# A change to a kernel

A Trainium2 kernel in raw Bass. Each change is traced through the code before it is run; then its result is given, and at the end why.

## The inputs

From the reference program:

~~~python
kernel_name = 'mk_decoder_preln_d1_seqx_r4_b1fb13'
~~~

The reference program's inputs, by name, type and shape:

~~~text
x: float32 [16, 128, 512]
ctx_2048: float32 [16, 128, 512]
mask_BxS2_ik0: int32 [16, 128]
L0_attn_Wqkv: float32 [512, 1536]
L0_attn_bqkv: float32 [1536]
L0_attn_Wo: float32 [512, 512]
L0_attn_bo: float32 [512]
L0_xattn_Wq: float32 [512, 512]
L0_xattn_bq: float32 [512]
L0_xattn_Wk: float32 [512, 512]
L0_xattn_bk: float32 [512]
L0_xattn_Wv: float32 [512, 512]
L0_xattn_bv: float32 [512]
L0_xattn_Wo: float32 [512, 512]
L0_xattn_bo: float32 [512]
L0_xattn_ln_gamma: float32 [512]
L0_xattn_ln_beta: float32 [512]
L0_xattn_residual_scale: float32 []
L0_ffn_gate_weight: float32 [64, 512]
L0_ffn_Wg: float32 [64, 352, 512]
L0_ffn_Wu: float32 [64, 352, 512]
L0_ffn_Wd: float32 [64, 512, 352]
L0_ffn_Sg: float32 [704, 512]
L0_ffn_Su: float32 [704, 512]
L0_ffn_Sd: float32 [512, 704]
~~~

## The kernel

This version passes the check below. Parts that the changes do not touch are left out, as marked.

~~~python
import concourse.bass as bass
from concourse import mybir
import math
from contextlib import ExitStack
F32 = mybir.dt.float32
F32R = mybir.dt.float32r
BF16 = mybir.dt.bfloat16
F16 = mybir.dt.float16
I32 = mybir.dt.int32
U32 = mybir.dt.uint32
ALU = mybir.AluOpType
ACT = mybir.ActivationFunctionType
AX = mybir.AxisListType.X
P = 128
BATCH, SEQ, H = 16, 128, 512
T = BATCH * SEQ
KC = H // P
# ... lines 18 to 22 left out
E, TOPK, GROUPS, TOPG = 64, 6, 8, 3
GSIZE = E // GROUPS
CAP = 192
SLOTS = E * CAP
# ... lines 27 to 32 left out
def matmul3(pe, out, a, b, first, last):
    (ah, al), (bh, bl) = a, b
    pe.matmul(out, al, bh, start=first, stop=False)
    pe.matmul(out, ah, bl, start=False, stop=False)
    return pe.matmul(out, ah, bh, start=False, stop=last)
def transpose4(pe, bank, src, ident):
    for c in range(KC):
        ins = pe.transpose(bank[:, c * P:(c + 1) * P], src[:, c * P:(c + 1) * P], ident)
# ... lines 41 to 56 left out
        self.eng, self.sem, self.n = eng, sem, 0
# ... lines 58 to 68 left out
def self_uses():
    proj = [("qk", 0, i) for i in range(2 * KC)] + [("v", 0)]
    ex = [[("x", t) for t in range(b, 2 * XQ, 2)] for b in range(2)]
    for t in range(BATCH):
        one, two = self_extra(t)
        proj += [one] if one else []
# ... lines 75 to 87 left out
def self_phase(nc, x_in, pieces, bqkv, bo, out_x, stage, ident, kept, ctx_in, bk, bq, ahead_pieces, early):
    with ExitStack() as ctx:
# ... lines 90 to 94 left out
        def sem(name):
            sems.append(nc.alloc_semaphore("s_" + name))
            return sems[-1]
        def ring(make, name, n, *a):
            return [make(f"{name}{b}", *a) for b in range(n)]
        proj_use, ex_use = self_uses()
        W = XQ * P
        wi = kept["wqk"]
        wv = kept["wv"]
# ... lines 104 to 112 left out
        x_sb = kept["v"][0:3]
        xn = kept["v"][3:5]
# ... lines 115 to 117 left out
        xT = kept["xT"]
        qkT = kept["qkT"]
        cx_sb = kept["x"]
# ... lines 121 to 151 left out
        s_pj = sem("projection_in_psum")
# ... lines 153 to 190 left out
        def bank_of(use):
            return proj_use[use] % 2
        def filled(use):
            return proj_use[use] + 1
        def emptied(use):
            return proj_use[use] // 2 + 1
# ... lines 197 to 288 left out
        def _(pool):
# ... lines 290 to 299 left out
            chain.link(pool.tensor_scalar(bias_qk[:, 0:KC], bias_qk[:, 0:KC], SCALE, None, ALU.mult))
# ... lines 301 to 310 left out
            def attn_lo(t):
                pool.wait_ge(s_ah, t + 1)
                if t:
                    pool.wait_ge(s_pj, filled(("o", t - 1)))
# ... lines 315 to 337 left out
            for t in range(BATCH):
# ... lines 339 to 353 left out
                if t == 13:
                    pool.wait_ge(s_bk, 32)
                    pool.tensor_scalar(kept["bias_q"][:], kept["bias_q"][:], SCALE, None, ALU.mult).then_inc(s_bqs, 1)
# ... lines 357 to 360 left out
        def _(act):
# ... lines 362 to 365 left out
            act.dma_start(kept["bias_k"][:], bk.rearrange("(c p) -> p c", p=P),
                          allow_slow_non_contiguous=True).then_inc(s_bk, 16)
            act.dma_start(kept["bias_q"][:], bq.rearrange("(c p) -> p c", p=P),
                          allow_slow_non_contiguous=True).then_inc(s_bk, 16)
            def ctx_hi(m):
                act.wait_ge(s_kv[KC + m % 2], 16 * (m // 2 + 1))
                act.wait_ge(s_pj, filled(("v", 3 * XQ - 1) if m < XQ else ("cv", XQ - 1)))
# ... lines 373 to 376 left out
            def cross_x_hi(m):
                act.wait_ge(s_cxt, m + 1)
                act.wait_ge(s_pj, filled(("v", BATCH - 1)))
                act.activation(xT[1][0][:, :, m * P:(m + 1) * P], ex[(m + 1) % 2][:].rearrange("p (k s) -> p k s", k=KC),
                               ACT.Copy).then_inc(s_cxh, 1)
            def kv_hi(n):
                hi, _ = cross_weight(n)
                act.wait_ge(s_kv[n % KC], 16 * (n // KC + 1))
                act.wait_ge(s_pj, filled(("qk", QUADS - 1, 2 * KC - 1) if n < 2 * KC else ("v", BATCH - 1)))
                act.activation(hi, stage[:, n % KC, :], ACT.Copy).then_inc(s_kh, 1)
            def unit_out(use):
# ... lines 388 to 391 left out
                act.wait_ge(s_pj, filled(use))
                if kind == "ck":
                    act.wait_ge(s_sc, 3 * XQ)
                    act.activation(qkT[0][:, i, :], pj[bank_of(use)][:], ACT.Identity,
                                   bias=kept["bias_k"][:, i:i + 1]).then_inc(s_pr[bank_of(use)], 1)
                elif kind == "cq":
                    act.wait_ge(s_sc, BATCH)
                    act.activation(qkT[1][:, i, :], pj[bank_of(use)][:], ACT.Identity, bias=kept["bias_q"][:, i:i + 1],
                                   scale=SCALE).then_inc(s_pr[bank_of(use)], 1)
                else:
                    act.wait_ge(s_xt, BATCH)
                    act.activation(kept["v"][i][:], pj[bank_of(use)][:], ACT.Copy).then_inc(s_pr[bank_of(use)], 1)
# ... lines 404 to 411 left out
            def qk_out(q, i):
                use = ("qk", q, i)
                act.wait_ge(s_pj, filled(use))
                if q >= 2:
                    act.wait_ge(s_sc, XQ * (q - 1))
                act.activation(qkT[q % 2][:, i, :], pj[bank_of(use)][:], ACT.Identity, bias=bias_qk[:, i:i + 1],
# ... lines 418 to 433 left out
            def attn_hi(t):
                act.wait_ge(s_er[0], exchanged(0, ("pv", t)))
                if t:
                    act.wait_ge(s_pj, filled(("o", t - 1)))
# ... lines 438 to 452 left out
            for t in range(BATCH):
                one, two = self_extra(t)
# ... lines 455 to 458 left out
                if one:
                    unit_out(one)
# ... lines 461 to 505 left out
        def _(dve):
# ... lines 507 to 517 left out
            def normed(t):
# ... lines 519 to 521 left out
                dve.tensor_scalar(xn[t % 2][:], x_sb[t % 3][:], mv[t % 2][:, 0:1], rstd[t % 2][:, 0:1], ALU.subtract,
                                  ALU.mult).then_inc(s_xn, 1)
# ... lines 524 to 537 left out
            def v_out(t):
                use = ("v", t)
                dve.wait_ge(s_pj, filled(use))
# ... lines 541 to 570 left out
            def attn_out(t):
# ... lines 572 to 575 left out
                dve.tensor_tensor(attn[:], ex[0][:], rb[:], ALU.mult).then_inc(s_er[0], 1)
            def output(t):
                use = ("o", t)
                dve.wait_ge(s_pj, filled(use))
# ... lines 580 to 637 left out
        def _(pe):
# ... lines 639 to 652 left out
            def project_qk(q, i):
# ... lines 654 to 659 left out
                ins.then_inc(s_pj, 1)
            def project_v(t):
# ... lines 662 to 667 left out
                ins.then_inc(s_pj, 1)
            def unit(use):
# ... lines 670 to 692 left out
                ins.then_inc(s_pj, 1)
            def project_out(t):
# ... lines 695 to 699 left out
                ins.then_inc(s_pj, 1)
            def scores(t):
# ... lines 702 to 707 left out
                for c in range(KC):
                    for j in range(HPC):
                        r = slice(j * HD, (j + 1) * HD)
                        ins = pe.matmul(sc[j][:, c * P:(c + 1) * P], qkT[q % 2][r, c, toks], qkT[q % 2][r, KC + c, toks],
# ... lines 712 to 748 left out
            for t in range(BATCH):
                q, r = divmod(t, XQ)
                more = q + 1 < QUADS
                if more and r == 0:
                    for b in range(2):
                        last = XQ * (q + 2) - 2 + b
                        pe.wait_ge(s_er[ex_of(last)], exchanged(ex_of(last), ("x", last)))
                one, two = self_extra(t)
                scores(t)
                if one:
                    unit(one)
# ... lines 760 to 785 left out
CROSS_GROUPS = ((0, 1), (1, 3), (3, 5), (5, 7), (7, 9), (9, 11), (11, 13), (13, 15), (15, 16))
PAIR = 2
# ... lines 788 to 801 left out
def cross_context(t):
    q, r = divmod(t, XQ)
    if q + 2 >= QUADS:
        return []
# ... lines 806 to 812 stand in the diff
    for t in range(BATCH + 2):
        units = cross_units(t)
        proj += units[0:2]
        ex[1] += [("rb", t - 1)] if 1 <= t <= BATCH else []
# ... lines 817 to 826 left out
def cross_phase(nc, x_in, ctx_in, pieces, vecs, out_x, stage, kept, early, route, ident):
    with ExitStack() as ctx:
# ... lines 829 to 833 left out
        def sem(name):
            sems.append(nc.alloc_semaphore("c_" + name))
            return sems[-1]
        def ring(make, name, n, *a):
            return [make(f"{name}{b}", *a) for b in range(n)]
        proj_use, ex_use = cross_uses()
        W = XQ * P
        NG = len(CROSS_GROUPS)
        VR, XR = 6, 4
        wk = [w[:, :, 0:H] for w in kept["wqk"]]
        wv = [w[:, :, H:2 * H] for w in kept["wqk"]]
        wq = kept["wv"]
        wo = [sb("wo_hi", [P, KC, H], F32R), sb("wo_lo", [P, KC, H], F32R)]
        gate = [sb("gate_hi", [P, KC, E], F32R), sb("gate_lo", [P, KC, E], F32R)]
        bias_q = kept["bias_q"]
        bias_k = kept["bias_k"]
# ... lines 850 to 867 left out
        iota_cap = sb("iota_cap", [P, CAP], F16)
# ... lines 869 to 871 left out
        token = sb("token", [P, BATCH])
        tbase = sb("tbase", [E, BATCH])
        x_sb = kept["x"]
        stats = ring(sb, "stats", XR, [P, 6])
        mv = ring(sb, "mv", XR, [P, 2])
        rstd = ring(sb, "rstd", XR, [P, 1])
        nmr = ring(sb, "nmr", XR, [P, 1])
        ctx_sb = [kept["qkT"][1][:, KC + b, :] for b in range(2)]
# ... lines 880 to 885 stand in the diff
        rb = sb("rb", [P, H])
        attn = sb("attn", [P, H])
        aT = [sb("aT_hi", [P, KC, P], F32R), sb("aT_lo", [P, KC, P], F32R)]
        xb = [kept["qkT"][1][:, KC + 2 + b, :] for b in range(2)]
# ... lines 890 to 898 left out
        N1 = PAIR * TOPK * E
        counted = stage[:, 0:3, :].rearrange("p a b -> p (a b)")[:, 0:N1]
        onehot = [stage[:, 0:3, :].rearrange("p a b -> p (a b)")[:, N1 + b * N1 // 2:N1 + (b + 1) * N1 // 2].bitcast(F16)
                  for b in range(2)]
        entry = sb("entry", [P, PAIR * TOPK, CAP], F16)
# ... lines 904 to 907 left out
        prob = ring(sb, "prob", 2, [P, PAIR, E])
        gmax = sb("gmax", [P, PAIR, GROUPS])
        gtop = sb("gtop", [P, PAIR, 8])
        gidx = sb("gidx", [P, PAIR, 8], U32)
        gidf = sb("gidf", [P, PAIR, 8])
        gone = sb("gone", [P, PAIR, TOPG, GROUPS])
        gmask = sb("gmask", [P, PAIR, GROUPS])
        top = sb("top", [P, PAIR, 8])
        tidx = sb("tidx", [P, PAIR, 8], U32)
        tidf = sb("tidf", [P, PAIR, 8])
        chosen = sb("chosen", [P, PAIR + 1, E], BF16)
        posn = sb("posn", [P, PAIR, E])
        count = sb("count", [P, E])
        posk = sb("posk", [P, PAIR * TOPK])
        posm = sb("posm", [P, PAIR * TOPK])
        slotf = sb("slotf", [P, PAIR * TOPK])
        lmax = sb("lmax", [E, PAIR])
        lpos = sb("lpos", [E, PAIR])
# ... lines 926 to 942 left out
        s_pj = sem("projection_in_psum")
# ... lines 944 to 950 left out
        s_var3, s_rstd3, s_xf = sem("x3_var_ready"), sem("x3_rstd_ready"), sem("xf_ready")
        s_st, s_stf = ring(sem, "x3_stored", 2), ring(sem, "xf_stored", 2)
        s_ft, s_fh, s_fl = sem("xfT_in_psum"), sem("xfT_hi_ready"), sem("xfT_lo_ready")
        s_lg, s_lm = sem("logits_in_psum"), sem("logit_max_ready")
# ... lines 955 to 960 stand in the diff
            t, k, _, m = pieces[n][1]
            hi, lo = (wo, gate)[t]
            return (hi[:, k, :], lo[:, k, :]), m
        def bank_of(use):
            return proj_use[use] % 2
        def filled(use):
            return proj_use[use] + 1
        def emptied(use):
            return proj_use[use] // 2 + 1
        def exchanged(b, use):
            return ex_use[b][use] + 1
        def group_of(t):
            return [g for g, (a, b) in enumerate(CROSS_GROUPS) if a <= t < b][0]
        def context_count(m):
            return m - 2 * XQ + 1
        before = STAGES
# ... lines 977 to 1032 left out
        def _(pool):
# ... lines 1034 to 1037 left out
            def inv_std(m):
# ... lines 1039 to 1041 left out
                pool.tensor_scalar(nmr[m % XR][:], mv[m % XR][:, 0:1], rstd[m % XR][:, 0:1], -1.0, ALU.mult,
                                   ALU.mult).then_inc(s_rstd, 1)
            def context_lo(m):
                cols = slice(m % XQ * P, (m % XQ + 1) * P)
                pool.wait_ge(s_ch, context_count(m))
                pool.wait_ge(s_pj, filled(("v", m - XQ)))
# ... lines 1048 to 1055 left out
                pool.tensor_tensor(fac[:], fac[:], minus_half[:], ALU.pow).then_inc(s_fac, 1)
            def final_rstd(t):
                pool.wait_ge(s_var3, t + 1)
                if t:
                    pool.wait_ge(s_xf, t)
# ... lines 1061 to 1076 stand in the diff
                                      compare_op=ALU.not_equal, fill=1.0 + PROB_EPS, base=0, channel_multiplier=0))
                lk(pool.memset(pick[:, 0, KC:HD], 1.0))
                lk(pool.memset(spread[:], 0.0))
                lk(pool.affine_select(out=spread[:], in_=spread[:], pattern=[[-1, KC], [-HD, HPC], [0, HD]],
                                      compare_op=ALU.not_equal, fill=1.0, base=0, channel_multiplier=1))
# ... lines 1082 to 1091 left out
                lk(pool.affine_select(out=diag_pos[:], in_=diag_pos[:], pattern=[[1, P]],
                                      compare_op=ALU.is_equal, fill=0.0, base=0, channel_multiplier=-1))
                lk(pool.memset(chosen[:, PAIR, :], 0.0))
# ... lines 1095 to 1097 left out
                lk(pool.iota(iota_cap[:], pattern=[[1, CAP]], base=0, channel_multiplier=0,
                             allow_small_or_imprecise_dtypes=True))
                lk(pool.iota(token[:], pattern=[[P, BATCH]], base=0, channel_multiplier=1,
# ... lines 1101 to 1105 left out
                lk(pool.tensor_tensor(rs[:], rs[:], rs[:], ALU.mult))
# ... lines 1107 to 1109 left out
            for t in range(BATCH):
                if t >= 2:
                    final_rstd(t - 2)
                if t >= 1:
                    residual(t - 1)
                for m in cross_context(t):
# ... lines 1116 to 1132 stand in the diff
                (hi, _), m = split_piece(n)
                if n < KC:
                    act.wait_ge(early["wo"], 16 * KC)
                else:
                    act.wait_ge(s_stage[n % STAGES], 16)
                act.activation(hi, stage[:, n % STAGES, 0:m], ACT.Copy).then_inc(s_hi, 1)
            def context_hi(m):
                cols = slice(m % XQ * P, (m % XQ + 1) * P)
                act.wait_ge(s_c[m % 2], 16 * ((m - 2 * XQ) // 2 + 1))
                act.wait_ge(s_pj, filled(("v", m - XQ)))
                act.activation(cT[0][:, :, cols], ctx_sb[m % 2].rearrange("p (k s) -> p k s", k=KC),
                               ACT.Copy).then_inc(s_ch, 1)
            def x_hi(m):
                cols = slice(m % XQ * P, (m % XQ + 1) * P)
                act.wait_ge(s_xt, m - XQ + 1)
                if m >= 2 * XQ:
                    act.wait_ge(s_pj, filled(("q", m // XQ - 1, KC - 1)))
# ... lines 1150 to 1160 left out
            def values_out(use):
                t = use[1]
                act.wait_ge(s_pj, filled(use))
# ... lines 1164 to 1166 left out
            def unit_out(use):
# ... lines 1168 to 1171 left out
                act.wait_ge(s_pj, filled(use))
# ... lines 1173 to 1188 left out
            def attn_hi(t):
                if t < 0:
                    act.wait_ge(s_bvb, 1)
                else:
                    act.wait_ge(s_er[0], exchanged(0, ("pv", t)))
                    act.wait_ge(s_pj, filled(("o", t - 1)))
# ... lines 1195 to 1200 left out
            def route_exp(t):
# ... lines 1202 to 1205 left out
                act.activation(prob[g % 2][:, t - CROSS_GROUPS[g][0], :], ex[0][:, 0:E], ACT.Exp, bias=lneg[:, t:t + 1],
# ... lines 1207 to 1213 left out
            for t in range(BATCH):
                units = cross_units(t)
                fresh = cross_fresh(t)
                late = [u for u in (cross_units(t - 1)[2:3] if t else []) if u[0] == "q" and u[2] == 0]
# ... lines 1218 to 1223 left out
                for u in late:
# ... lines 1225 to 1258 left out
        def _(dve):
# ... lines 1260 to 1271 left out
            def small_constants():
                dve.wait_ge(s_mask, 16)
                link(dve.tensor_scalar(attend[:], imask[:], 0.5, None, ALU.is_gt))
                dve.tensor_scalar(not_bias[:], attend[:], 1.0, CLIP, ALU.subtract, ALU.mult).then_inc(s_att, 1)
            def delta_eps():
                dve.wait_ge(s_const, 1)
                link(dve.reciprocal(eps_rs[:], rs[:]))
                link(dve.tensor_scalar(eps_rs[:], eps_rs[:], LN_EPS, None, ALU.mult))
# ... lines 1280 to 1304 left out
            def attn_out(t):
# ... lines 1306 to 1308 left out
                dve.tensor_tensor(attn[:], ex[0][:], rb[:], ALU.mult).then_inc(s_er[0], 1)
            def values_bias():
                use = ("o", -1)
                dve.wait_ge(s_const, 1)
                dve.wait_ge(s_pj, filled(use))
                dve.tensor_tensor(bias_out[:], pj[bank_of(use)][:], bias_out[:], ALU.add).then_inc(s_pr[bank_of(use)], 1)
                dve.wait_ge(s_pr[bank_of(use)], emptied(use))
            def output(t):
                use = ("o", t)
                dve.wait_ge(s_pj, filled(use))
# ... lines 1319 to 1323 left out
            def delta(t):
                dve.wait_ge(s_fac, t + 1)
                link(dve.scalar_tensor_tensor(dlt, dlt, mv2[:, 0:1], gamma[:], ALU.subtract, ALU.mult))
# ... lines 1327 to 1329 left out
                dve.scalar_tensor_tensor(x3[t % 2][:], dlt, fac[:, 0:1], xb[t % 2], ALU.mult, ALU.add).then_inc(s_x3, 1)
# ... lines 1331 to 1341 left out
            def rank_experts(g):
                a, b = CROSS_GROUPS[g]
# ... lines 1344 to 1348 left out
                link(dve.tensor_tensor(pr, pr, lsum[:, a:b].unsqueeze(2).broadcast_to([P, n, E]), ALU.mult))
# ... lines 1350 to 1359 left out
                for i in range(n):
                    ins = dve.tensor_tensor(gone[:, i, :, :], iota8[:].unsqueeze(1).broadcast_to([P, TOPG, GROUPS]),
                                            gidf[:, i, 0:TOPG].unsqueeze(2).broadcast_to([P, TOPG, GROUPS]), ALU.is_equal)
# ... lines 1363 to 1366 left out
                link(dve.tensor_tensor(grouped, grouped, gmask[:, 0:n, :].rearrange("p t g -> p (t g)").unsqueeze(2)
                                       .broadcast_to([P, n * GROUPS, GSIZE]), ALU.mult))
            def choose_experts(g):
                a, b = CROSS_GROUPS[g]
                n = b - a
                pr = prob[g % 2]
                hot = onehot[g % 2]
# ... lines 1374 to 1383 left out
                dve.tensor_copy(route["weight"][:, a * TOPK:b * TOPK].rearrange("p (t k) -> p t k", k=TOPK),
                                top[:, 0:n, 0:TOPK])
                if g >= 2:
                    dve.wait_ge(s_tab, g - 1)
                for i in range(n):
                    ins = dve.tensor_tensor(hot[:, i * TOPK * E:(i + 1) * TOPK * E].rearrange("p (k e) -> p k e", k=TOPK),
                                            iota64[:].unsqueeze(1).broadcast_to([P, TOPK, E]),
                                            tidf[:, i, 0:TOPK].unsqueeze(2).broadcast_to([P, TOPK, E]), ALU.is_equal)
                link(ins)
                with nc.allow_low_precision(reason="zeros and a single one are summed"):
                    for i in range(n):
                        ins = dve.tensor_reduce(chosen[:, PAIR - n + i, :], onehot[g % 2][:, i * TOPK * E:(i + 1) * TOPK * E
                                                                                          ].rearrange("p (k e) -> p e k", k=TOPK),
                                                AX, ALU.add)
                    ins.then_inc(s_choice, 1)
            def place_tokens(g):
                a, b = CROSS_GROUPS[g]
                n = b - a
                cols = slice(a * TOPK, b * TOPK)
                m = slice(0, n * TOPK)
# ... lines 1404 to 1407 left out
                dve.tensor_tensor(count[:], sc[0][:, 0, n * E:(n + 1) * E], count[:], ALU.add).then_inc(s_posr, 1)
                for i in range(n):
                    part = slice(i * TOPK * E, (i + 1) * TOPK * E)
                    ins = dve.tensor_tensor(counted[:, part].rearrange("p (k e) -> p k e", k=TOPK),
# ... lines 1412 to 1423 stand in the diff
                                         float(CAP), posm[:, m].rearrange("p (t k) -> p t k", k=TOPK), ALU.mult, ALU.add)
                link(dve.tensor_reduce(lnew[:], lpos[:, 0:n], AX, ALU.max))
                dve.tensor_copy(route["slot"][:, cols], slotf[:, m])
                dve.tensor_tensor(last_tok[:], last_tok[:], lnew[:], ALU.max)
            def enter_names(g):
                dve.wait_ge(s_tab, g + 1)
                dve.tensor_tensor(route["table"][:, 0:CAP], sc[1][0:E, 0, 0:CAP], route["table"][:, 0:CAP],
                                  ALU.add).then_inc(s_tabr, 1)
# ... lines 1432 to 1436 left out
            for t in range(BATCH):
                fresh = cross_fresh(t)
                choosing, placing, entering = ([g for g in range(NG) if group_steps(g)[s] == t] for s in range(3))
# ... lines 1440 to 1470 left out
                for g in entering:
                    enter_names(g)
# ... lines 1473 to 1477 left out
                    choose_experts(g)
                row_sums(t)
            one, two, three = range(NG - 3, NG)
            delta(BATCH - 2)
# ... lines 1482 to 1487 stand in the diff
            route_max(BATCH - 2)
            rank_experts(two)
# ... lines 1490 to 1503 stand in the diff
        def _(pe):
            def fill(use):
                if emptied(use) > 1:
                    pe.wait_ge(s_pr[bank_of(use)], emptied(use) - 1)
# ... lines 1508 to 1512 left out
            def unit(use):
# ... lines 1514 to 1532 left out
                ins.then_inc(s_pj, 1)
# ... lines 1534 to 1536 left out
            def scores(t):
# ... lines 1538 to 1545 left out
                placed, entered = ([g for g in range(NG) if group_steps(g)[s] < t] for s in (1, 2))
                if placed:
                    pe.wait_ge(s_posr, len(placed))
                if entered:
                    pe.wait_ge(s_tabr, len(entered))
# ... lines 1551 to 1580 left out
            def project_out(t):
# ... lines 1582 to 1586 left out
                ins.then_inc(s_pj, 1)
# ... lines 1588 to 1597 left out
            def positions(t, g):
                a, b = CROSS_GROUPS[g]
                n = b - a
                pe.wait_ge(s_choice, g + 1)
                if t < BATCH:
                    pe.wait_ge(s_clip, 2 * t + 1)
                elif g:
                    pe.wait_ge(s_posr, g)
                out = sc[0][:, 1, :]
                for i in range(n):
                    pe.matmul(out[0:E, i * P:(i + 1) * P], chosen[:, PAIR - n + i, :], diag_pos[:], start=True, stop=True)
                out = sc[0][:, 0, :]
                pe.matmul(out[:, 0:(n + 1) * E], before_me[:], chosen[:, PAIR - n:PAIR + 1, :].rearrange("p t e -> p (t e)"),
                          start=True, stop=False)
                for i in range(n):
                    ins = pe.matmul(out[:, (i + 1) * E:(n + 1) * E].rearrange("p (t e) -> p t e", e=E), all_ones[:],
                                    chosen[:, PAIR - n + i, :].unsqueeze(1).broadcast_to([P, n - i, E]), start=False,
                                    stop=i == n - 1)
                ins.then_inc(s_pos, 1)
# ... lines 1617 to 1631 stand in the diff
                fresh = cross_fresh(t)
                scores(t)
                if t >= 1:
                    widen(t - 1)
                for u in units[0:1]:
                    unit(u)
                for g in range(NG):
                    if group_steps(g)[1] == t:
                        positions(t, g)
# ... lines 1641 to 1644 left out
                for g in range(NG):
                    if group_steps(g)[2] == t:
                        table_part(t, g)
# ... lines 1648 to 1662 left out
                if t == 2:
                    pe.wait_ge(s_const, 1)
                sums(t)
                attend_v(t)
# ... lines 1667 to 1679 stand in the diff
M, MCH = 352, ((0, 128), (128, 128), (256, 96))
REST = CAP - P
XP = ((1, 0, 0, 128), (2, 1, 0, 64), (3, 1, 64, 64), (3, 0, 0, 128))
XPN = len(XP)
COLS = LANES * CAP // P
# ... lines 1685 to 1688 left out
class Pair:
# ... lines 1690 to 1693 left out
    def last(self):
# ... lines 1695 to 1699 left out
def expert_phase(nc, wg_in, wu_in, wd_in, xf, table, y_out, ident, shared_in, shared_raw, shared_loaded):
    turns = E // 2
    with ExitStack() as ctx:
# ... lines 1703 to 1707 left out
        def sem(name):
            sems.append(nc.alloc_semaphore("e_" + name))
            return sems[-1]
        def two(make, name, *a):
            return [make(f"{name}{b}", *a) for b in range(2)]
        names = sb("names", [P, E * CAP // P], U32)
# ... lines 1714 to 1723 left out
        h_raw = [two(sb, f"h_raw{p}_", [P, 3, CAP]) for p in range(2)]
# ... lines 1725 to 1727 left out
        low = two(sb, "low", [P, 2, CAP])
        total = sb("total", [P, 3, 2, CAP])
# ... lines 1730 to 1758 left out
        def before(g, b, n):
            if isinstance(g.n, int) and 2 * g.n + b < n:
                return None
            if n == 1:
                return (g, 0) if b == 1 else (g.last(), 1)
            return (g.last(), b)
        @block.sync
        def _(sp):
            def load_gu(g, b, first):
                if not first:
# ... lines 1769 to 1772 left out
            def load_d(g, b, first):
                if not first:
                    sp.wait_ge(s_dr, g.n - 1)
                row = (2 * g.n + b) * M
                raw, loaded = raw_d[g.odd][b], s_ld[g.odd][b]
                sp.dma_start(raw[:, 0:2, :], wd_in[bass.ds(row, 2 * P), :].rearrange("(c p) n -> p c n", p=P)
                             ).then_inc(loaded, 16)
                sp.dma_start(raw[0:96, 2, :], wd_in[bass.ds(row + 2 * P, 96), :]).then_inc(loaded, 16)
            def store_main(g, b):
                e = 2 * g.n + b
                sp.wait_ge(s_ym, e + 1)
                sp.dma_start(y_out[bass.ds(e * CAP, P), :], y_main[b][:]).then_inc(s_stm[b], 16)
            def store_rest(g):
                sp.wait_ge(s_yr, g.n + 1)
                for b in range(2):
                    sp.dma_start(y_out[bass.ds((2 * g.n + b) * CAP + P, REST), :], y_rest[b * REST:(b + 1) * REST, :]
# ... lines 1789 to 1797 left out
            def turn(g, first, last):
                if not last:
                    if not first:
                        load_gu(g.next(), 0, False)
                    load_gu(g.next(), 1, False)
                if not first:
                    store_main(g.last(), 0)
                if not last:
                    for b in range(2):
                        load_d(g.next(), b, first)
                if not first:
                    store_main(g.last(), 1)
                    store_rest(g.last())
# ... lines 1811 to 1822 left out
        def _(pool):
            def gather(g, part):
# ... lines 1825 to 1830 left out
                if not isinstance(n, int):
                    pool.tensor_tensor(carry[:], xones[:], xones[:], ALU.mult)
# ... lines 1833 to 1870 left out
        def _(act):
# ... lines 1872 to 1890 left out
            def low_part(g, b, c):
                n, m = MCH[c][1], (b + c) % 2
                act.wait_ge(s_gu, 3 * (2 * g.n + b) + c + 1)
                act.activation(low[m][0:n], gu[m][0:n, :, CAP:2 * CAP], ACT.Copy).then_inc(s_low, 1)
# ... lines 1895 to 1910 left out
            def half(g, b, last):
                f = before(g, b, 2)
                if f is not None:
                    main_out(*f)
                if b == 0:
                    x_hi(g, 1)
# ... lines 1917 to 1933 stand in the diff
                hidden_hi(g, b, 2)
            gu_hi(pair(0), 0, 0)
            gu_hi(pair(0), 0, 1)
            x_hi(pair(0), 0)
# ... lines 1938 to 1948 left out
        def _(dve):
# ... lines 1950 to 1957 left out
            def sums(g, b, c):
                n, m = MCH[c][1], (b + c) % 2
                dve.wait_ge(s_low, 3 * (2 * g.n + b) + c + 1)
                dve.tensor_tensor(total[0:n, c], gu[m][0:n, :, 0:CAP], low[m][0:n], ALU.add).then_inc(s_sum, 1)
            def hidden(g, b, c):
                n, e = MCH[c][1], 2 * g.n + b
                h = h_raw[g.odd][b][0:n, c, :]
                dve.wait_ge(s_silu, 3 * e + c + 1)
                dve.tensor_tensor(h, total[0:n, c, 1, :], h, ALU.mult).then_inc(s_mul, 1)
# ... lines 1967 to 1978 left out
            def half(g, b, first, last):
                if b == 1 and not first:
                    rest_out(g.last())
                if b == 0:
                    x_lo(g, 1)
                elif not last:
                    x_lo(g.next(), 0)
                more = not (last and b == 1)
                sums(g, b, 0)
                if more:
                    gu_lo(*nxt(g, b), 0)
                hidden(g, b, 0)
                sums(g, b, 1)
                if more:
# ... lines 1993 to 2000 stand in the diff
            dve.tensor_copy(by_pair[:, :, 0], turned[0][:, :, 0])
            dve.tensor_copy(by_pair[0:REST, :, 1], turned[1][0:REST, :, 0])
            dve.tensor_copy(by_pair[REST:P, :, 1], turned[1][REST:P, :, 1])
            dve.tensor_copy(by_pair[:, :, 2], turned[2][:, :, 1]).then_inc(s_names, 1)
# ... lines 2005 to 2017 left out
        def _(pe):
# ... lines 2019 to 2026 left out
            def gate_up(g, b):
# ... lines 2028 to 2030 left out
                toks = slice(b * CAP, (b + 1) * CAP)
                for c, (m, n) in enumerate(MCH):
                    if not (isinstance(g.n, int) and 3 * e + c < 2):
                        pe.wait_ge(s_sum, 3 * e + c - 1)
                    for w, bank in ((wg, gu[(b + c) % 2][:, 0]), (wu, gu[(b + c) % 2][:, 1])):
                        for k in range(KC):
                            pe.matmul(bank[0:n, 0:2 * CAP], w[b][0][:, k, m:m + n], xT[:, :, k, toks], start=k == 0,
                                      stop=False)
                            ins = pe.matmul(bank[0:n, 0:CAP], w[b][1][:, k, m:m + n], xT[:, 0, k, toks], start=False,
# ... lines 2040 to 2052 left out
            def down_rest(g):
# ... lines 2054 to 2058 left out
                for c, (_, n) in enumerate(MCH):
                    for b in range(2):
                        ins = pe.matmul(dn_rest[b * REST:(b + 1) * REST, :], h_raw[g.odd][b][0:n, c, P:CAP],
# ... lines 2062 to 2068 left out
            def turn(g, first, last):
                gate_up(g, 0)
                if not first:
                    down_main(g.last(), 1)
                    down_rest(g.last())
                if not last:
                    turn_tokens(g.next(), 0, 2)
                gate_up(g, 1)
                if not last:
# ... lines 2078 to 2086 left out
def shared_phase(nc, raw, loaded, xf, x3, y_in, out, weight, slot, ident):
    quads = BATCH // QT
    with ExitStack() as ctx:
# ... lines 2090 to 2094 left out
        def sem(name):
            sems.append(nc.alloc_semaphore("h_" + name))
            return sems[-1]
# ... lines 2098 to 2106 left out
        yk = two(sb, "yk", [P, TOPK * H])
        acc = two(sb, "acc", [P, H])
        o_sb = two(sb, "o", [P, H])
        idx = two(sb, "idx", [P, TOPK], U32)
        w_t = two(sb, "w_t", [P, TOPK])
# ... lines 2112 to 2122 left out
        s_yk = [[sem(f"rows_gathered{b}_{k}") for k in range(TOPK)] for b in range(2)]
# ... lines 2124 to 2138 left out
        per_tile = 1 + TOPK
        @block.sync
        def _(sp):
            def load_xf(q):
                sp.dma_start(xf_sb[:], xf[bass.ds(q * QT * P, QT * P), :].rearrange("(t p) h -> p t h", p=P)).then_inc(s_xf, 16)
            def load_x3(q, t, first):
                b = t % 2
                if not first:
# ... lines 2147 to 2155 left out
            def turn(q, last):
                if not last:
                    sp.wait_ge(s_t, QT * (q + 1))
                    load_xf(q + 1)
                for t in range(QT):
                    store(q, t)
                    if not (last and t >= QT - 2):
# ... lines 2163 to 2170 left out
        def _(pool):
            pool.memset(ones[:], 1.0).then_inc(s_ones, 1)
            pool.wait_ge(s_ones, 1)
            def gather(q, t, first):
                b = t % 2
                n = q * (QT // 2) + t // 2
                if not first:
                    pool.wait_ge(s_acc[b], TOPK * n)
                pool.tensor_copy(idx[b][:], slot[:, bass.ds((q * QT + t) * TOPK, TOPK)]).then_inc(s_idx[b], 1)
                pool.wait_ge(s_idx[b], n + 1)
                if not isinstance(q, int):
                    pool.tensor_tensor(carry[b][:], ones[:], ones[:], ALU.mult)
                for k in range(TOPK):
# ... lines 2184 to 2192 left out
        def _(act):
# ... lines 2194 to 2205 left out
            def turn(q, last):
# ... lines 2207 to 2212 left out
                if not last:
# ... lines 2214 to 2222 left out
        def _(dve):
# ... lines 2224 to 2234 left out
            def routed(q, t, ks):
                b = t % 2
                n = q * (QT // 2) + t // 2
                if ks[0] == 0:
                    dve.wait_ge(s_x3[b], 16 * (n + 1))
                    dve.tensor_copy(w_t[b][:], weight[:, bass.ds((q * QT + t) * TOPK, TOPK)]).then_inc(s_wt[b], 1)
                    dve.wait_ge(s_wt[b], n + 1)
                for k in ks:
                    dve.wait_ge(s_yk[b][k], 16 * (n + 1))
                    dve.scalar_tensor_tensor(acc[b][:], yk[b][:, k * H:(k + 1) * H], w_t[b][:, k:k + 1], acc[b][:],
                                             ALU.mult, ALU.add).then_inc(s_acc[b], 1)
                    dve.wait_ge(s_acc[b], TOPK * n + k + 1)
            def finish(q, t, first):
# ... lines 2248 to 2250 left out
                if not first:
                    dve.wait_ge(s_st[b], 16 * n)
                dve.tensor_tensor(o_sb[b][:], dn[b][:], acc[b][:], ALU.add).then_inc(s_o[b], 1)
            def turn(q, first, last):
                for c, (_, n) in enumerate(SCH):
                    dve.wait_ge(s_silu, len(SCH) * q + c + 1)
                    if not (first and c < 2):
                        dve.wait_ge(s_hl, len(SCH) * q + c - 1)
                    dve.tensor_tensor(h_raw[c % 2][0:n, :], up[c % 2][0:n, :], act_g[c % 2][0:n, :], ALU.mult).then_inc(s_mul, 1)
                    if c >= 1:
                        hidden_lo(q, c - 1, first)
                    if 1 <= c <= 4 and not first:
                        early = (c - 1) // 2
                        routed(q, early, range(3 * ((c - 1) % 2), 3 * ((c - 1) % 2) + 3))
                hidden_lo(q, len(SCH) - 1, first)
                if not last:
                    x_lo(q + 1)
                for t in range(QT):
                    if t >= 2 or first:
                        routed(q, t, range(TOPK))
                    finish(q, t, first and t < 2)
            def hidden_lo(q, c, first):
# ... lines 2273 to 2284 left out
        def _(pe):
            def turn_tokens(q, first):
# ... lines 2287 to 2292 left out
            def hidden(q, first):
                pe.wait_ge(s_tl, QT * (q + 1))
                for c, (m, n) in enumerate(SCH):
                    if not (first and c < 2):
                        pe.wait_ge(s_mul, len(SCH) * q + c - 1)
                    for w, bank in ((sg, gt[c % 2]), (su, up[c % 2])):
                        for k in range(KC):
                            ins = matmul3(pe, bank[0:n, :], (w[0][:, k, m:m + n], w[1][:, k, m:m + n]),
                                          (xT[0][:, k, :], xT[1][:, k, :]), k == 0, k == KC - 1)
                    ins.then_inc(s_gu, 1)
            def down(q, first):
                pe.wait_ge(s_hl, len(SCH) * (q + 1))
                for t in range(QT):
                    if not (first and t < 2):
# ... lines 2307 to 2314 left out
            def turn(q, first, last):
                hidden(q, first)
                if not last:
                    turn_tokens(q + 1, False)
                if first:
                    pe.wait_ge(s_wl, len(pieces))
                down(q, first)
# ... lines 2322 to 2345 left out
def build(nc, a, out):
    with ExitStack() as ctx:
        ident = ctx.enter_context(nc.sbuf_tensor("ident", [P, P], F32))
        weight = ctx.enter_context(nc.sbuf_tensor("weight", [P, BATCH * TOPK], F32))
        slot = ctx.enter_context(nc.sbuf_tensor("slot", [P, BATCH * TOPK], U32))
# ... lines 2351 to 2353 left out
        table = ctx.enter_context(nc.sbuf_tensor("table", [E, CAP + P - REST], F32))
# ... lines 2355 to 2361 left out
        with ExitStack() as attention:
# ... lines 2363 to 2365 left out
            kept = dict(wqk=[sb("wqk_hi", [P, KC, 2 * H], F32R), sb("wqk_lo", [P, KC, 2 * H], F32R)],
                        wv=[sb("wv_hi", [P, KC, H], F32R), sb("wv_lo", [P, KC, H], F32R)],
                        xT=[[sb(f"xT{b}_hi", [P, KC, XQ * P], F32R), sb(f"xT{b}_lo", [P, KC, XQ * P], F32R)] for b in range(2)],
                        qkT=[sb(f"qkT{b}", [P, 2 * KC, XQ * P]) for b in range(2)],
                        v=[sb(f"v{i}", [P, H]) for i in range(5)], x=[sb(f"x{i}", [P, H]) for i in range(XQ)],
                        bias_k=sb("bias_k", [P, KC]), bias_q=sb("bias_q", [P, KC]))
            self_phase(nc, a['x'], self_pieces, a['L0_attn_bqkv'], a['L0_attn_bo'], x1, stage, ident, kept,
                       a['ctx_2048'], a[n + 'bk'], a[n + 'bq'], ahead_pieces, early)
            cross_phase(nc, x1, a['ctx_2048'], cross_pieces,
                        [a[n + k] for k in ('bq', 'bk', 'bv', 'bo', 'ln_gamma', 'ln_beta', 'residual_scale')], x3,
                        stage, kept, early, dict(mask=a['mask_BxS2_ik0'], xf=xf, table=table, weight=weight, slot=slot),
                        ident)
        shared_loaded = nc.alloc_semaphore("shared_weights_loaded")
        with ExitStack() as kept:
            shared_raw = [kept.enter_context(nc.sbuf_tensor(name, shape, F32)) for name, shape in
# ... lines 2381 to 2399 left out
~~~

## The check

Each version is built for the chip and then run in the instruction-level simulator with its race detector on. The run must end, and the outputs must be finite and agree with the reference within bounds. A version can fail by a data race, a semaphore race, a deadlock, NaN or inf, wrong values, a read of memory that it has not written, or a refusal by the build. The simulator fills memory that was never written with NaN and refuses most reads of bytes that still belong to an earlier tile.

## Change 1, to the kernel above

~~~diff
--- before.py
+++ after.py
@@ -806,7 +806,7 @@
     return [XQ * (q + 2) + s for s in ((), (), (0, 1), (2, 3))[r]]
 def group_steps(g):
     last = CROSS_GROUPS[g][1] - 1
-    return last + 3, last + 4, last + 5
+    return last + 3, last + 4, last + 6
 def cross_uses():
     proj = []
     ex = [[], []]
@@ -880,6 +880,8 @@
         cT, xT = kept["xT"]
         qT = kept["qkT"][1][:, 0:KC, :]
         kT = [kept["qkT"][0][:, b * KC:(b + 1) * KC, :] for b in range(2)]
+        late_entry = kept["qkT"][0][:, 0:KC, :].rearrange("p k n -> p (k n)")[:, 0:(PAIR + 1) * TOPK * CAP // 2].bitcast(
+            F16).rearrange("p (k s) -> p k s", s=CAP)
         v_sb = kept["v"] + [sb("v5", [P, H])]
         prT = sb("prT", [P, HPC, KC, P])
         rinv = sb("rinv", [P, P])
@@ -955,6 +957,7 @@
         s_choice, s_pos, s_posr = sem("choice_ready"), sem("positions_in_psum"), sem("positions_read")
         s_bo, s_bvb = sem("bias_out_ready"), sem("bias_v_spread")
         s_posk, s_entry = sem("slots_of_tokens_ready"), sem("table_entries_ready")
+        s_late = sem("late_entries_ready")
         s_tab, s_tabr = sem("table_part_in_psum"), sem("table_part_read")
         s_dve, s_pool = sem("dve_step"), sem("pool_step")
         def split_piece(n):
@@ -1061,16 +1064,16 @@
                 lk(pool.tensor_tensor(rstd3[:], mv3[:, 1:2], eps[:], ALU.add))
                 lk(pool.tensor_tensor(rstd3[:], rstd3[:], minus_half[:], ALU.pow))
                 pool.tensor_scalar(nmr3[:], mv3[:, 0:1], rstd3[:, 0:1], -1.0, ALU.mult, ALU.mult).then_inc(s_rstd3, 1)
-            def table_entries(g):
+            def table_entries(g, i):
                 a, b = CROSS_GROUPS[g]
                 pool.wait_ge(s_posk, g + 1)
                 if g:
                     pool.wait_ge(s_tab, g)
-                for i in range(b - a):
-                    for k in range(i * TOPK, (i + 1) * TOPK):
-                        ins = pool.tensor_scalar(entry[:, k, :], iota_cap[:], posk[:, k:k + 1], token[:, a + i:a + i + 1],
-                                                 ALU.is_equal, ALU.mult)
-                ins.then_inc(s_entry, 1)
+                for k in range(i * TOPK, (i + 1) * TOPK):
+                    ins = pool.tensor_scalar(entry[:, k, :], iota_cap[:], posk[:, k:k + 1], token[:, a + i:a + i + 1],
+                                             ALU.is_equal, ALU.mult)
+                if i == b - a - 1:
+                    ins.then_inc(s_entry, 1)
             def constants():
                 lk(pool.memset(pick[:], 0.0))
                 lk(pool.affine_select(out=pick[:], in_=pick[:], pattern=[[-1, KC], [1, HD]],
@@ -1116,17 +1119,18 @@
                     context_lo(m)
                 for m in cross_fresh(t + 1):
                     inv_std(m)
-                for g in range(NG):
-                    if group_steps(g)[1] == t:
-                        table_entries(g)
                 if t >= 1:
                     delta_factor(t - 1)
+                for g in range(NG - 3):
+                    for i in range(CROSS_GROUPS[g][1] - CROSS_GROUPS[g][0]):
+                        if group_steps(g)[1] + i == t:
+                            table_entries(g, i)
             final_rstd(BATCH - 2)
             residual(BATCH - 1)
             delta_factor(BATCH - 1)
             final_rstd(BATCH - 1)
-            for g in range(NG - 3, NG):
-                table_entries(g)
+            for i in range(PAIR):
+                table_entries(NG - 3, i)
         @block.scalar
         def _(act):
             def split_hi(n):
@@ -1412,12 +1416,20 @@
                                             onehot[g % 2][:, part].rearrange("p (k e) -> p k e", k=TOPK),
                                             posn[:, i, :].unsqueeze(1).broadcast_to([P, TOPK, E]), ALU.mult)
                 link(ins)
+                late = g >= NG - 2
                 if g:
-                    dve.wait_ge(s_entry, g)
+                    dve.wait_ge(s_entry, min(g, NG - 2))
                 dve.tensor_reduce(posk[:, m], counted[:, 0:n * TOPK * E].rearrange("p (a e) -> p a e", e=E), AX,
                                   ALU.add).then_inc(s_posk, 1)
                 link(dve.tensor_tensor(lpos[:, 0:n], lmax[:, 0:n], tbase[:, a:b], ALU.add))
                 dve.wait_ge(s_posk, g + 1)
+                if late:
+                    dve.wait_ge(s_pj, len(proj_use))
+                    first = (g - NG + 2) * PAIR * TOPK
+                    for k in range(n * TOPK):
+                        ins = dve.tensor_scalar(late_entry[:, first + k, :], iota_cap[:], posk[:, k:k + 1],
+                                                token[:, a + k // TOPK:a + k // TOPK + 1], ALU.is_equal, ALU.mult)
+                    ins.then_inc(s_late, 1)
                 dve.tensor_scalar(posm[:, m], posk[:, m], float(CAP - 1), None, ALU.min)
                 link(dve.scalar_tensor_tensor(lpos[:, 0:n], lmax[:, 0:n], 0.0, lpos[:, 0:n], ALU.is_gt, ALU.mult))
                 dve.scalar_tensor_tensor(slotf[:, m].rearrange("p (t k) -> p t k", k=TOPK), tidf[:, 0:n, 0:TOPK],
@@ -1482,6 +1494,7 @@
             attn_out(BATCH - 1)
             attn_lo(BATCH - 1)
             place_tokens(one)
+            enter_names(one - 1)
             output(BATCH - 1)
             final_lo(BATCH - 2)
             delta(BATCH - 1)
@@ -1490,14 +1503,12 @@
             final_lo(BATCH - 1)
             choose_experts(two)
             route_max(BATCH - 1)
-            enter_names(one)
             place_tokens(two)
             rank_experts(three)
             choose_experts(three)
-            enter_names(two)
             place_tokens(three)
             enter_names(three)
-            dve.wait_ge(s_tabr, NG)
+            dve.wait_ge(s_tabr, NG - 2)
             link(dve.tensor_copy(route["table"][:, CAP - 1:CAP], last_tok[:]))
             dve.tensor_copy(route["table"][:, CAP:CAP + P - REST], route["table"][:, 0:P - REST])
         @block.tensor
@@ -1617,15 +1628,20 @@
             def table_part(t, g):
                 a, b = CROSS_GROUPS[g]
                 out = sc[1][0:E, 0, 0:CAP]
-                pe.wait_ge(s_entry, g + 1)
+                late = g >= NG - 2
+                if late:
+                    pe.wait_ge(s_late, g - NG + 3)
+                else:
+                    pe.wait_ge(s_entry, g + 1)
                 if t < BATCH:
                     pe.wait_ge(s_clip, 2 * t + 2)
                 if g:
-                    pe.wait_ge(s_tabr, g)
+                    pe.wait_ge(s_tabr, min(g, NG - 3))
                 hot = onehot[g % 2]
                 for k in range((b - a) * TOPK):
-                    ins = pe.matmul(out, hot[:, k * E:(k + 1) * E], entry[:, k, :], start=k == 0,
-                                    stop=k == (b - a) * TOPK - 1)
+                    row = late_entry[:, (g - NG + 2) * PAIR * TOPK + k, :] if late else entry[:, k, :]
+                    ins = pe.matmul(out, hot[:, k * E:(k + 1) * E], row, start=k == 0 and not late,
+                                    stop=k == (b - a) * TOPK - 1 and g not in (NG - 3, NG - 2))
                 ins.then_inc(s_tab, 1)
             for t in range(BATCH):
                 units = cross_units(t)
@@ -1667,13 +1683,14 @@
             one, two, three = range(NG - 3, NG)
             widen(BATCH - 1)
             positions(BATCH, one)
+            table_part(BATCH, one - 1)
             turn_final(BATCH - 2)
             project_out(BATCH - 1)
             logits(BATCH - 2)
             turn_final(BATCH - 1)
             logits(BATCH - 1)
+            positions(BATCH, two)
             table_part(BATCH, one)
-            positions(BATCH, two)
             table_part(BATCH, two)
             positions(BATCH, three)
             table_part(BATCH, three)
@@ -1917,17 +1934,17 @@
                 elif not last:
                     x_hi(g.next(), 0)
                 more = not (last and b == 1)
+                low_part(g, b, 0)
                 if more:
                     gu_hi(*nxt(g, b), 0)
-                low_part(g, b, 0)
                 silu(g, b, 0)
+                low_part(g, b, 1)
                 if more:
                     gu_hi(*nxt(g, b), 1)
-                low_part(g, b, 1)
                 hidden_hi(g, b, 0)
                 silu(g, b, 1)
+                low_part(g, b, 2)
                 d_hi(g, b, 0)
-                low_part(g, b, 2)
                 hidden_hi(g, b, 1)
                 silu(g, b, 2)
                 d_hi(g, b, 1)
@@ -1993,8 +2010,8 @@
                     gu_lo(*nxt(g, b), 1)
                 hidden(g, b, 1)
                 sums(g, b, 2)
+                hidden(g, b, 2)
                 d_lo(g, b)
-                hidden(g, b, 2)
             dve.wait_ge(s_nT, 1)
             by_pair = names[:].rearrange("p (g j) -> p g j", j=COLS)
             turned = [gu[0][:, 0, j * E:(j + 1) * E].rearrange("p (g b) -> p g b", b=2) for j in range(COLS)]
~~~

### Trace

1. Hunks in order.
- `group_steps`: third step `last + 5` becomes `last + 6`.
- `late_entry`: new F16 view over `kept["qkT"][0][:, 0:KC, :]`, the bytes of `kT[0]`.
- New semaphore `s_late`.
- `table_entries(g, i)`: one token tile per call on Pool, `s_entry` only on the last.
- Pool loop: only g < NG-3, spread over iterations, after `delta_factor`; the tail does only g = NG-3.
- `place_tokens`: `s_entry` wait capped; for the last two groups DVE writes `late_entry`.
- DVE tail: `enter_names(one - 1)` added, `enter_names(one)` and `(two)` removed, last wait `NG - 2`.
- `table_part`: late groups wait on `s_late`, and the last three groups accumulate in `sc[1][0:E, 0, 0:CAP]`.
- PE tail: `table_part(BATCH, one - 1)` added, `positions(two)` moved before `table_part(one)`.
- Expert phase: ACT `low_part` moved earlier, DVE `hidden(g, b, 2)` moved before `d_lo`.

2. Schedule. `CROSS_GROUPS` has NG = 9 entries, with last tokens 0,2,4,6,8,10,12,14,15. The steps (choose, place, enter) are g0 3,4,6; g1 5,6,8; g4 11,12,14; g5 13,14,16; g6 15,16,18. Is any group lost or done twice? In-loop entering covers g0..g4. g5 is now at 16, outside `range(BATCH)`, and the tail adds `table_part(BATCH, one - 1)` and `enter_names(one - 1)` with one = 6. Placing in the loop covers g0..g5 and the tail does 6, 7, 8. Each is done once.

3. Pool entries. g0 has n = 1: call at t=4, i=0 equals b-a-1, so `s_entry` = 1. g1: t=6 (i=0), t=7 (i=1, `s_entry` = 2). g5: t=14 and 15, `s_entry` = 6. The tail does i=0,1 of g6, `s_entry` = 7. Both calls wait `s_posk >= g+1` and `s_tab >= g`, so `entry` is not overwritten before `table_part(g-1)` has read it. At t=6 Pool waits `s_tab >= 1`, from PE `table_part(6, 0)`. That one needs `s_entry >= 1` (Pool t=4) and `s_clip >= 14`. Pool's `inv_std` for t+1 and `delta_factor(5)` are issued before the wait, so nothing printed that PE needs in iteration 6 is behind it. A middle trip, t=12: `table_entries(4, 0)` waits `s_tab >= 4`, from `table_part(12, 3)`, whose entries finished at Pool t=11. No cycle.

4. `posk` overwrite. `place_tokens(g)` waits `s_entry >= g`: g1 at DVE t=6 needs 1 (Pool t=4); g2 at t=8 needs 2 (Pool t=7); g5 at t=14 needs 5 (Pool t=13). These are met by earlier Pool iterations. g6 needs 6 (Pool t=15). g7 needs min(7,7) = 7, the Pool tail. g8 needs 7, and Pool made exactly 7 increments. For g8 the previous readers of `posk` are DVE's own late loop and the `posm` instruction behind it in `place_tokens(7)`; the `link` calls that follow them make DVE wait on `s_dve` before the new write.

5. `onehot[g % 2]` overwrite. `choose_experts(g)` waits `s_tab >= g-1`. g2 at t=7 needs `table_part(6, 0)`; g6 at t=15 needs `table_part(14, 4)`, giving `s_tab` = 5. g7 in the tail needs 6, from `table_part(BATCH, 5)`. g8 needs 7, from `table_part(BATCH, 6)`, which read `onehot[0]`, the same buffer g8 writes. Closed.

6. Score banks. `scores(t)` counts groups with step < t: t=7 waits `s_tabr >= 1`, and `enter_names(0)` runs at DVE t=6. t=15: entered = g0..g4, wait 5, made at t=14. Place and enter now fall in one DVE iteration, for instance place(1) and enter(0) at t=6. PE does `positions(6, 1)` then `table_part(6, 0)`. Whichever DVE does first, its PE producer waits on neither: `positions` needs `s_choice` and `s_clip`, `table_part` needs `s_entry`, `s_clip`, `s_tabr >= 0`. They write different tensors, `sc[0]` and `sc[1]`.
At t = BATCH `table_part(16, 5)` has no `s_clip` wait. Has `sc[1]` of tile 15 been read? PE has already issued `sums(15)` and `attend_v(15)`, which consume the probabilities made from those clipped scores, and `widen(15)` behind them; their waits are left out, but `positions(BATCH, one)` rests on the same order.

7. Tail, walked with values.
- PE: `positions(6)` needs `s_choice` 7 (t=15) and `s_posr` 6. `table_part(5)` needs `s_entry` 6, `s_tabr` min(5,6) = 5: made. `s_tab` = 6.
- DVE: `place(6)`, then `enter(5)` waits `s_tab` 6 and makes `s_tabr` 6.
- PE goes on through `project_out(15)` and `logits(15)`; DVE issues `output(15)`, `final_lo(15)`, `choose(7)` (`s_tab` 6) and `route_max(15)`.
- PE `positions(7)` needs `s_choice` 8, `s_posr` 7: made. DVE `place(7)` needs that and `s_entry` 7. Pool gets there after `final_rstd(15)`, which comes before DVE `final_lo(15)`, and needs `s_posk` 7, `s_tab` 6.
- PE `table_part(6)`: `s_entry` 7, `s_tabr` 6. `s_tab` = 7, so `choose(8)` proceeds. `table_part(7)`: `s_late >= 1`, from place(7).
- `positions(8)`: `s_choice` 9, `s_posr` 8. `place(8)` makes `s_late` 2, `table_part(8)` needs 8-9+3 = 2. `s_tab` = 9.
- `enter(8)` waits 9 and makes `s_tabr` 7 = NG-2. The final wait is met. No deadlock.

8. PSUM accumulation. g6: `start` true at k=0, `stop` withheld. g7: no start, no stop. g8: no start, stop at k=5. The Trainium skill's PSUM page says a start clears the bits of the whole bank over the written quadrants. Does another start fall in that bank in between? Only `positions(8)` lies between, and it writes `sc[0]`; a live separate tensor, and its two halves `[:, 0, :]` and `[:, 1, :]` are not `sc[1]`. The same 64 partitions and 192 columns are named by all three, so g7 and g8 add. DVE reads once, at `enter(8)`, and gets the sum of three disjoint contributions. That replaces three adds.

9. `late_entry` bytes. 3·6·192/2 = 1728 fp32 columns. With XQ = 4 the half-tensor has 4·512 = 2048. 3456 F16 = 18 rows of 192. g7 uses rows 0..11, g8 first = 12, rows 12..17; n = 1 gives 6 rows. PE reads the same indices. The bitcast chain has the form of `onehot`.
Who last used `kT[0]`? PE scores, all issued before `project_out(15)`. DVE waits `s_pj >= len(proj_use)`, all projections; PE matmuls complete in program order per the TensorE page, so every score read has finished. ACT's K writes were waited for by those scores. `output(15)` on DVE already needs PE past `project_out(15)`, so the wait cannot block.

10. Legality. DVE `tensor_scalar` takes F16 `iota_cap`, two fp32 `[P,1]` scalars (same dtype), SBUF in and out, no accumulation. Token values to 2047 are exact in F16. `posk` is read after `dve.wait_ge(s_posk, g + 1)`. `iota_cap` and `token` are written by Pool constants; `s_entry >= 7` orders them before DVE. Only the last of twelve writes increments `s_late`; DVE is FIFO and the increment is on the engine instruction.

11. Expert ACT order. `low_part(c)` overwrites `low[(b+c)%2]`, last read by `sums` two chunks back. Its wait `s_gu >= 3e+c+1` implies PE's `s_sum >= 3e+c-1`, exactly that read. Moving it earlier keeps this. `gu_hi` only moves later. DVE `sums0, gu_lo0, hidden0, sums1, gu_lo1, hidden1, sums2, hidden2` against ACT `low0, gu_hi0, silu0, low1, gu_hi1, hidden_hi0, silu1, low2, d_hi0, hidden_hi1, silu2`: each wait looks back. `low2` needs gate_up chunk 2, which needs only sums0.

12. `hidden(2)` before `d_lo`. Hidden 2 needs silu 2, reached without `d_lo`. Could PE have relied on `d_lo` being earlier than `hidden(2)`, through `hidden_hi(2)`? The waits of `down_main` are left out, so this stays the one open point; nothing printed shows such reliance.

13. Weighing. Counts, views and tail order all close. The riskiest new access is the DVE write into `kT[0]`'s bytes, closed by `dve.wait_ge(s_pj, len(proj_use))`. The leftover doubt is the unprinted PE wait on the low down weights. The forecast is a pass.

Verdict before the run: it passes the check (chance of passing: 84 in 100).

### Result

The version passed the check. It also gave the right result on a Trainium2 chip.

## Why change 1 passed

A near version deadlocked:

~~~text
DeadlockException: Deadlock detected!
simulate(): machine quiescent with 21 timeline(s) still parked — deadlock:
  core 0 I-5059: parked on SemWait { wait: SyncWait { sync_type: semaphore, id: 173, ant_name: Some("c_table_part_in_psum"), wait_mode: sem_ge_imm, wait_value: Some(6), wait_reg: None }, receive_overhead_ns: 35 }
  core 0 I-5586: parked on SemWait { wait: SyncWait { sync_type: semaphore, id: 164, ant_name: Some("c_logit_max_ready"), wait_mode: sem_ge_imm, wait_value: Some(16), wait_reg: None }, receive_overhead_ns: 4 }
[cut]
~~~

From that version to this one:

~~~diff
--- before.py
+++ after.py
@@ -1495,4 +1495,5 @@
             attn_lo(BATCH - 1)
             place_tokens(one)
+            enter_names(one - 1)
             output(BATCH - 1)
             final_lo(BATCH - 2)
@@ -1683,4 +1684,5 @@
             widen(BATCH - 1)
             positions(BATCH, one)
+            table_part(BATCH, one - 1)
             turn_final(BATCH - 2)
             project_out(BATCH - 1)
~~~

It could most easily have broken where `return last + 3, last + 4, last + 6` pushes a group out of the main loop. `CROSS_GROUPS[5]` is `(9, 11)`, so its last token is 10 and its third step is 16, outside `range(BATCH)`. The in-loop `table_part` calls then cover g0 to g4 and bring `s_tab` to 5. The tail line `table_part(BATCH, one - 1)`, with one = 6, makes it 6, and `enter_names(one - 1)` makes `s_tabr` 6.

The near version lacks both calls, and its message shows a wait for `c_table_part_in_psum` at 6. Two printed waits ask for that value: Pool's `pool.wait_ge(s_tab, g)` for g = 6 and DVE's `dve.wait_ge(s_tab, g - 1)` for g = 7. The message does not say which one I-5059 is. Likely DVE stops in `choose_experts(two)`, so `route_max(BATCH - 1)` behind it never brings `c_logit_max_ready` to 16. PE meanwhile needs `s_choice` 8 in `positions(BATCH, two)`, which stands before the next `table_part`, so the cycle closes.

The deciding rule comes from the code: every `s_tab` value awaited needs its `table_part` issued before anything that depends on that wait. Only the pair was run; restoring one of the two calls alone is not run, though `pe.wait_ge(s_tabr, min(g, NG - 3))` would still ask for 6 at g = 6.

The trace in hindsight. Step 2 decided it by finding g5 at 16 and naming the tail call. Steps 5 and 7 then tied `s_tab` 6 to `choose_experts(two)` and to Pool's tail. Recounted: `s_entry` ends at 7, `s_late` at 2, `s_tab` at 9 and `s_tabr` at 7; `late_entry` takes 1728 of 2048 fp32 columns. Step 6 rested on left-out waits in `sums`, `attend_v` and `widen`, and step 12 on those of `down_main`. The simulator pass settles both for the simulator, and the chip run gave the right result.

To carry over. When a software-pipelined step is delayed by one iteration, recompute which groups now fall past the loop's end, and check that both the producer's and the consumer's tails issue them before any wait that needs their count.
